# A change to a kernel

A Trainium2 kernel in raw Bass for eight cores. Each change is traced through the code before it is run; then its result is given, and at the end why.

## The inputs

From the reference program:

~~~python
kernel_name = 'mk_macaron_d1_jaxref_2048_daf3ff'
def setup_inputs(seed: int = 0):
    np.random.seed(seed)
    _w = jnp.asarray
    def _L0_attn_setup():
        import jax, jax.numpy as jnp
        import numpy as np
        HIDDEN = 2048
        NUM_HEADS = 16
        HEAD_DIM = 128
        BLOCK_SIZE = 64
        NUM_ACTIVE_BLOCKS = 4
        NEG_INF = -1e+30
        def _block_diagonal_additive_mask(seq_len: int) -> jnp.ndarray:
            bandwidth = NUM_ACTIVE_BLOCKS // 2
            bid = jnp.arange(seq_len) // BLOCK_SIZE
            active = jnp.abs(bid[:, None] - bid[None, :]) <= bandwidth
            return jnp.where(active, 0.0, NEG_INF).astype(jnp.float32)
        key = jax.random.key(seed)
        k0, k1, k2, k3, k4 = jax.random.split(key, 5)
        B, S = (2, 2048)
        scale = 1.0 / np.sqrt(HIDDEN)
        return {'hidden_states': jax.random.normal(k0, (B, S, HIDDEN), dtype=jnp.float32), 'Wq': jax.random.normal(k1, (HIDDEN, NUM_HEADS * HEAD_DIM), dtype=jnp.float32) * scale, 'Wk': jax.random.normal(k2, (HIDDEN, NUM_HEADS * HEAD_DIM), dtype=jnp.float32) * scale, 'Wv': jax.random.normal(k3, (HIDDEN, NUM_HEADS * HEAD_DIM), dtype=jnp.float32) * scale, 'Wo': jax.random.normal(k4, (NUM_HEADS * HEAD_DIM, HIDDEN), dtype=jnp.float32) * scale}
    _L0_attn_in = _L0_attn_setup()
    def _L0_ffn_setup():
        import jax, jax.numpy as jnp
        import numpy as np
        B, S, D, K, R = (4, 2048, 2048, 8, 64)
        key = jax.random.key(seed)
        ks = jax.random.split(key, 7)
        x = jax.random.normal(ks[0], (B, S, D), dtype=jnp.float32)
        U = jax.random.normal(ks[1], (K, D, R), dtype=jnp.float32) * 0.02
        V = jax.random.normal(ks[2], (K, R, D), dtype=jnp.float32) * 0.02
        W1 = jax.random.normal(ks[3], (D, D), dtype=jnp.float32) * 0.02
        b1 = jnp.zeros((D,), dtype=jnp.float32)
        W2 = jax.random.normal(ks[4], (D, K), dtype=jnp.float32) * 0.02
        b2 = jnp.zeros((K,), dtype=jnp.float32)
        return {'x': x, 'U': U, 'V': V, 'W1': W1, 'b1': b1, 'W2': W2, 'b2': b2}
    _L0_ffn_in = _L0_ffn_setup()
    _d = {
        "L0_attn_hidden_states": _L0_attn_in["hidden_states"],
        "L0_attn_Wq": _L0_attn_in["Wq"],
        "L0_attn_Wk": _L0_attn_in["Wk"],
        "L0_attn_Wv": _L0_attn_in["Wv"],
        "L0_attn_Wo": _L0_attn_in["Wo"],
        "L0_ffn_U": _L0_ffn_in["U"],
        "L0_ffn_V": _L0_ffn_in["V"],
        "L0_ffn_W1": _L0_ffn_in["W1"],
        "L0_ffn_b1": _L0_ffn_in["b1"],
        "L0_ffn_W2": _L0_ffn_in["W2"],
        "L0_ffn_b2": _L0_ffn_in["b2"],
    }
    _x0 = _d["L0_attn_hidden_states"]
    _d["L0_attn_hidden_states"] = jax.random.normal(jax.random.fold_in(jax.random.key(seed), 1), (4, 4096, 2048), dtype=_x0.dtype)
    del _x0
    return _d
~~~

## The kernel

This version passes the check below. Parts that the changes do not touch are left out, as marked.

~~~python
from collections import deque
from contextlib import ExitStack
import numpy as np
import ml_dtypes
import concourse.bass as bass
import concourse.mybir as mybir
from concourse.bass_utils import run_bass_kernel_spmd
F32 = mybir.dt.float32
BF16 = mybir.dt.bfloat16
AF = mybir.ActivationFunctionType
ALU = mybir.AluOpType
AX = mybir.AxisListType
BF = ml_dtypes.bfloat16
D = 2048
NT = 17
NQ = 16
NEG = -1.0e30
EPS = 1e-5
QSCALE = float(128 ** -0.5)
GROUPS = [(0, 3), (3, 2), (5, 3), (8, 3), (11, 3), (14, 3)]
QGROUPS = [(0, 3), (3, 2), (5, 3), (8, 3), (11, 3), (14, 2)]
NG = 6
GROUP_OF = {t: g for g, (a, n) in enumerate(GROUPS) for t in range(a, a + n)}
PAIRS = 8
class Signal:
    def __init__(self, h, name, known):
        self.h, self.name, self.n, self.at, self.known = h, name, 0, {}, known
    def mark(self, key, by=1):
        self.n += by
        self.at[key] = self.n
        return self.h, by
    def of(self, key):
        if self.known is None:
            return 1
        return self.known[self.name][key]
class Waiter:
    def __init__(self, e):
        self.e, self.seen = e, {}
    def wait_ge(self, sig, key):
        v = sig.of(key)
        if self.seen.get(sig.name, 0) < v:
            self.seen[sig.name] = v
            self.e.wait_ge(sig.h, v)
    def own(self, sig):
        if self.seen.get(sig.name, 0) < sig.n:
            self.seen[sig.name] = sig.n
            self.e.wait_ge(sig.h, sig.n)
def tiles(L, g):
    a, n = (GROUPS if L == "a" else QGROUPS)[g]
    return range(a, a + n)
def schedule():
    steps = []
    go = steps.append
    bank = {"at": 0, "of": 5, "last": [None] * 5}
    def r(evict):
        i = bank["at"]
        bank["at"] = (i + 1) % bank["of"]
        before, bank["last"][i] = bank["last"][i], evict
        return i, before
# ... lines 60 to 65 left out
    xslot = {}
# ... lines 67 to 69 left out
    def load_x(t, w1=None):
        s, before = xs.popleft()
        xslot[("a", t)] = s
        go(("load_x", t, s, before, w1))
    def ln_stats(k, L, ts, use):
        go(("ln_stats", k, L, tuple(ts), use))
    def ln_apply(k, L, i, t, use):
        n = xn[L]
        xn[L] = n + 1
        go(("ln_apply", k, L, i, t, use, n))
        return n
    def ln_turn(L, n, dst, g, w, i, t, use):
        for half in range(2):
            go(("ln_turn", L, n, half, dst, g, w, i, t, use, tb["n"]))
            tb["n"] += 1
    def w1(L, g, e):
        i, before = r(("act_h", (L, g, e)))
        s = hs[L]
        hs[L] += 1
        go(("w1", L, g, e, i, before))
        logits(L)
        go(("relu", L, g, e, i, s))
        lg_late[L] = (g, e, s)
    def logits(L):
        if lg_late[L] is not None:
            g, e, s = lg_late[L]
            lg_late[L] = None
            go(("logits", L, g, e, s, soft_at[0]))
    def softmax(L, g):
        soft.add((L, g))
        soft_at[0] = (L, g)
        go(("softmax", L, g))
# ... lines 102 to 105 left out
        def z(t, i):
            s = zs[L]
            zs[L] += 1
            go(("z", L, g, t, i, s))
            return s
        def zturn(t, s):
            k = zts[L]
            zts[L] += 1
            go(("zturn", L, g, t, s, tb["n"], k))
            tb["n"] += 1
            return k
# ... lines 117 to 136 left out
    def ln2_do(g, i):
        t = GROUPS[g][0] + i
        n = ln_apply(1, "a", i, t, "ln2")
        xs.append((xslot[("a", t)], t))
        return n
# ... lines 142 to 144 left out
        def begin():
            ln_stats(1, "a", tiles("a", g), "ln2")
            for i in range(min(2, n)):
                kept[i] = ln2_do(g, i)
        def one(i):
            def run():
                ln_turn("a", kept[i], "xn2s", g, n, i, GROUPS[g][0] + i, "ln2")
                if i == n - 1:
                    go(("store_xn2", g))
                if i == 0 and n == 3:
                    kept[2] = ln2_do(g, 2)
            return run
# ... lines 157 to 161 left out
        def begin():
            ln_stats(0, "a", tiles("a", g), "ln1")
            for i in range(min(2, n)):
                kept[i] = ln_apply(0, "a", i, a + i, "ln1")
        def one(i):
            def run():
                ln_turn("a", kept[i], "xnT", g, n, i, a + i, "ln1")
                if i == 0 and n == 3:
                    kept[2] = ln_apply(0, "a", 2, a + 2, "ln1")
            return run
# ... lines 172 to 215 left out
            def more_x(g=g):
                for t in tiles("a", g + 1):
                    if ("a", t) not in xslot:
                        load_x(t)
# ... lines 220 to 241 left out
    events = {}
# ... lines 243 to 247 left out
    def between():
        for f in events.pop(slot[0], []):
            f()
        slot[0] += 1
    def start_unit(k, pr, t):
        u = units[0]
        units[0] += 1
        events.setdefault(k + 4, []).append(lambda: go(("values", u, pr, t)))
        events.setdefault(k + 3, []).append(lambda: go(("turn", u, pr, t)))
        events.setdefault(k, []).append(lambda: go(("scores", u, pr, t)))
    ready_after = [(0, 2), (2, 4), (4, 7), (7, 10), (10, 13), (13, 16)]
    for pr in range(PAIRS):
# ... lines 260 to 284 left out
    loaded = set()
    def load_x1(t):
        s, *before = xc_free.popleft()
        xslot[("c", t)] = s
        loaded.add(t)
        go(("load_x1", t, s, tuple(before)))
    def wo(t, cg):
        i, before = r(("dve_x2", (t, cg)))
        go(("wo", t, cg, i, before))
    def store_x2(t):
        go(("store_x2", t))
        xc_free.append((xslot[("c", t)], "x2", t))
    go(("load_o", 0))
    for t in range(0, 3):
        load_x1(t)
    go(("load_o", 1))
    for t in range(3, 5):
        load_x1(t)
    for cg in range(4):
        for t in range(3):
# ... lines 305 to 343 left out
    def load_x2(t):
        s, *before = xc_free.popleft()
        xslot[("c", t)] = s
        go(("load_x2", t, s, tuple(before)))
# ... lines 348 to 351 left out
        def begin():
            ln_stats(0, "c", tiles("c", g), "ln3")
            for i in range(min(2, n)):
                kept[i] = ln_apply(0, "c", i, a + i, "ln3")
        def one(i):
            def run():
                ln_turn("c", kept[i], "xnT", g, n, i, a + i, "ln3")
                if i == 0 and n == 3:
                    kept[2] = ln_apply(0, "c", 2, a + 2, "ln3")
            return run
# ... lines 362 to 407 left out
def emit(known):
    nc = bass.Bass("TRN2", target_bir_lowering=False)
    steps, xslot, where, tb_first, n_units = schedule()
    dx = nc.dram_tensor("x", [NT * 128, D], F32, kind="ExternalInput")
    dw1 = nc.dram_tensor("w1", [D, D], F32, kind="ExternalInput")
    dwq = nc.dram_tensor("wq", [D, D], F32, kind="ExternalInput")
    dwk = nc.dram_tensor("wk", [D, D], F32, kind="ExternalInput")
    dwv = nc.dram_tensor("wv", [D, D], F32, kind="ExternalInput")
    dwo = nc.dram_tensor("wo", [D, D], F32, kind="ExternalInput")
    dvf = nc.dram_tensor("vflat", [D, 512], F32, kind="ExternalInput")
    duf = nc.dram_tensor("uflat", [512, D], F32, kind="ExternalInput")
    dw2 = nc.dram_tensor("w2p", [128, 128], F32, kind="ExternalInput")
    db1 = nc.dram_tensor("b1t", [128, 16], F32, kind="ExternalInput")
    db2 = nc.dram_tensor("b2b", [128, 8], F32, kind="ExternalInput")
    didb = nc.dram_tensor("d_idb", [128, 128], BF16, kind="ExternalInput")
    dy = nc.dram_tensor("y", [NQ * 128, D], F32, kind="ExternalOutput")
    x1d = nc.dram_tensor("x1d", [NQ * 128, D], F32, kind="Internal")
    x2d = nc.dram_tensor("x2d", [NQ * 128, D], F32, kind="Internal")
    xn2d = nc.dram_tensor("xn2d", [128, 16 * NT * 128], BF16, kind="Internal")
    od = nc.dram_tensor("od", [128, 16 * NQ * 128], BF16, kind="Internal")
    ctx = ExitStack()
    base = (nc.sbuf_base + 31) // 32 * 32
    def at(name, off, cols, dt):
        return nc.alloc_sbuf_tensor_at(name, [128, cols], dt, offset=base + off)
    def psum(name, cols):
        return ctx.enter_context(nc.psum_tensor(name, [128, cols], F32))
    sigs = {}
    def S(name):
        if name not in sigs:
            sigs[name] = Signal(ctx.enter_context(nc.semaphore(name)), name, known)
        return sigs[name]
    def view(t, off, *dims):
        return bass.AP(t, off, [[t.ap().ap[0][0], 128], *[list(d) for d in dims]])
    W1a = [at(f"W1a{s}", 16384 * s, 8192, BF16) for s in range(4)]
# ... lines 442 to 449 left out
    zTa = [at(f"zTa{s}", 205056 + 1024 * s, 512, BF16) for s in range(3)]
    xoff = [0, 12288, 20480, 32768, 45056, 57344]
    xn2T = [at(f"xn2T{g}", xoff[g], 16 * 128 * GROUPS[g][1], BF16) for g in range(NG)]
    Praw = [at(f"Praw{s}", 73728 + 3072 * s, 768, F32) for s in range(2)]
    Pn = [at(f"Pn{s}", 79872 + 1536 * s, 768, BF16) for s in range(2)]
    PTs = [at(f"PTs{s}", 82944 + 1536 * s, 768, BF16) for s in range(2)]
    ost = [at(f"ost{s}", 86016 + 1536 * s, 768, BF16) for s in range(3)]
    slab = [122880, 98304]
    wS = {(n, s): at(f"w{n}S{s}", slab[s] + 8192 * j, 4096, BF16)
          for j, n in enumerate("kqv") for s in range(2)}
    kqv = [147456, 173056]
    Kb = [at(f"Kb{s}", kqv[s], 2 * NT * 128, BF16) for s in range(2)]
    Vb = [at(f"Vb{s}", kqv[s] + 8704, NT * 256, BF16) for s in range(2)]
    Qb = [at(f"Qb{s}", kqv[s] + 17408, 2 * NQ * 128, BF16) for s in range(2)]
    woff = [122880, 0, 16384, 32768]
    Wo = [at(f"Wo{s}", woff[s], 8192, BF16) for s in range(4)]
    Ob = [at(f"Ob{s}", 147456 + 12288 * s, 16 * 384, BF16) for s in range(2)]
# ... lines 467 to 477 left out
    def tiny(name, cols, dt):
        size = cols * (4 if dt == F32 else 2)
        t = at(name, small[0], cols, dt)
        small[0] += (size + 31) // 32 * 32
        return t
# ... lines 483 to 485 left out
    idb = tiny("idb", 128, BF16)
# ... lines 487 to 490 left out
    exb = tiny("exb", 24, F32)
    alb = [tiny(f"alb{s}", 24, F32) for s in range(2)]
    smb = tiny("smb", 12, F32)
    att = [tiny(f"att{s}", 8, F32) for s in range(2)]
    R = [psum(f"R{i}", 512) for i in range(5)]
    pL = psum("pL", 512)
    pS = psum("pS", 1024)
    pT = pS.bitcast(BF16)
    pPT = pL.bitcast(BF16)
    X = {"a": Xa, "c": Xc}
    W1 = {"a": W1a, "c": W1c}
    V = {"a": Va, "c": Vc}
    U = {"a": Ua, "c": Uc}
# ... lines 504 to 508 left out
    def xbuf(L, t):
        return X[L][xslot[(L, t)]]
    def xnt(L, g):
        return xnT[L][g % 2] if L == "a" else xnT[L][where[g]]
    def w_cols(dram, col0, width):
        n = dram.shape[1]
        return bass.AP(dram, col0, [[n, 128], [128 * n, 16], [1, width]])
    def w_rows(dram, row0):
        return bass.AP(dram, row0 * D, [[D, 128], [128 * D, 4], [1, D]])
    def wcol(t, off, width):
        return view(t, off, (512, 16), (1, width))
    def unit(t):
        j0 = 1 if t == 0 else 0
        return j0, j0 * 128, 384 - j0 * 128
    last_unit = {}
    unit_of = {}
    for st in steps:
# ... lines 526 to 529 left out
    for st in steps:
        if st[0] == "v":
            last_v[st[1]][st[2]] = (st[1], st[2], st[3])
    soft_order = {L: [st[2] for st in steps if st[0] == "softmax" and st[1] == L] for L in "ac"}
    ost_of = {}
    for pr in range(PAIRS):
        for g in range(NG):
            ost_of[(pr, g)] = pr * NG + g
    before_c = {0: 4, 1: 5, 2: 0, 3: 1}
    def w1_key(e):
        return ("lo" if e % 4 < 2 else "hi", e // 4)
    def sync(e):
        sp = Waiter(e)
        for st in steps:
            kind = st[0]
            if kind == "load_x":
                _, t, s, before, w1 = st
                if before is not None:
                    sp.wait_ge(S("dve_xn"), ("ln2", before))
                    if before < NQ:
                        sp.wait_ge(S(f"x1_stored{s}"), before)
# ... lines 551 to 569 left out
            elif kind == "load_xn2T":
                _, g, after = st
                a, n = GROUPS[g]
                if after is None:
                    sp.wait_ge(S("pe_v"), last_v["a"][NG - 1])
                    sp.wait_ge(S("pe_w1"), ("a", NG - 1, 15))
                else:
                    sp.wait_ge(S("pe_w1"), ("a", NG - 1, after))
                sp.wait_ge(S(f"xn2_stored{g}"), g)
                e.dma_start(view(xn2T[g], 0, (n * 128, 16), (1, n * 128)),
                            bass.AP(xn2d, a * 128, [[16 * NT * 128, 128], [NT * 128, 16],
                                                    [1, n * 128]])).then_inc(
                    *S(f"xn2T_loaded{g}").mark(g, 16))
            elif kind == "values":
                _, u, pr, t = st
                g = GROUP_OF[t]
                a, n = QGROUPS[g]
                if t == a + n - 1:
                    o = ost_of[(pr, g)] % 3
                    sp.wait_ge(S("dve_o"), u)
                    dst = bass.AP(od, 2 * pr * NQ * 128 + a * 128,
                                  [[16 * NQ * 128, 128], [NQ * 128, 2], [1, n * 128]])
                    e.dma_start(dst, view(ost[o], 0, (n * 128, 2), (1, n * 128))).then_inc(
                        *S(f"o_stored{o}").mark((pr, g), 16))
            elif kind in ("load_x1", "load_x2"):
                _, t, s, before = st
                if before[0] == "proj":
                    sp.wait_ge(S("pe_proj"), before[1:])
                elif before[0] == "attention":
                    sp.wait_ge(S("pe_o"), n_units - 1)
                    for g in (3, 4, 5):
                        sp.wait_ge(S(f"o_stored{ost_of[(PAIRS - 1, g)] % 3}"), (PAIRS - 1, g))
                elif before[0] == "x2":
                    sp.wait_ge(S(f"x2_stored{s}"), before[1])
                else:
                    sp.wait_ge(S(f"y_stored{s}"), before[1])
                src = x1d if kind == "load_x1" else x2d
                if kind == "load_x1":
                    sp.wait_ge(S(f"x1_stored{xslot[('a', t)]}"), t)
                else:
                    sp.wait_ge(S(f"x2_stored{x2_slot[t]}"), t)
                e.dma_start(Xc[s][:, :], src[t * 128:(t + 1) * 128, :]).then_inc(
                    *S(f"xc_loaded{s}").mark((kind, t), 16))
            elif kind == "load_o":
                g = st[1]
                a, n = QGROUPS[g]
                if g < 2:
                    sp.wait_ge(S("pe_o"), last_unit[PAIRS - 2])
                else:
                    sp.wait_ge(S("pe_wo"), (sum(QGROUPS[g - 2]) - 1, 3))
                for pr in range(PAIRS):
                    sp.wait_ge(S(f"o_stored{ost_of[(pr, g)] % 3}"), (pr, g))
                e.dma_start(view(Ob[g % 2], 0, (n * 128, 16), (1, n * 128)),
                            bass.AP(od, a * 128, [[16 * NQ * 128, 128], [NQ * 128, 16],
                                                  [1, n * 128]])).then_inc(
                    *S(f"o_loaded{g % 2}").mark(g, 16))
            elif kind == "store_x2":
                t = st[1]
                s = x2_slot[t]
                sp.wait_ge(S("dve_x2"), (t, 3))
                e.dma_start(x2d[t * 128:(t + 1) * 128, :], Xc[s][:, :]).then_inc(
                    *S(f"x2_stored{s}").mark(t, 16))
            elif kind == "store":
                t = st[2]
                s = xslot[("c", t)]
                sp.wait_ge(S("dve_u"), ("c", t, 3))
                e.dma_start(dy[t * 128:(t + 1) * 128, :], Xc[s][:, :]).then_inc(
                    *S(f"y_stored{s}").mark(t, 16))
        for t in range(NQ):
            sp.wait_ge(S(f"y_stored{xslot[('c', t)]}"), t)
    def gpsimd(e):
        gp = Waiter(e)
        for st in steps:
# ... lines 643 to 656 left out
            elif kind == "slabs":
# ... lines 658 to 666 left out
                for n, src in (("k", dwk), ("q", dwq), ("v", dwv)):
                    e.dma_start(view(wS[(n, s)], 0, (256, 16), (1, 256)),
                                w_cols(src, pr * 256, 256)).then_inc(
                        *S(f"slab_{n}{s}").mark(pr, 16))
            elif kind == "load_wo":
                cg = st[1]
                gp.wait_ge(S("pe_proj"), (PAIRS - 2, 5) if cg == 0 else
                           (PAIRS - 1, {1: 1, 2: 2, 3: 4}[cg]))
                e.dma_start(wcol(Wo[cg], 0, 512), w_cols(dwo, cg * 512, 512)).then_inc(
                    *S(f"wo_loaded{cg}").mark(cg, 16))
            elif kind == "load_w1c":
                s = st[1]
                if s == 0:
                    gp.wait_ge(S("pe_o"), n_units - 1)
                    for g in (3, 4, 5):
                        gp.wait_ge(S(f"o_stored{ost_of[(PAIRS - 1, g)] % 3}"), (PAIRS - 1, g))
                else:
                    gp.wait_ge(S("pe_wo"), (NQ - 1, s - 1))
                e.dma_start(wcol(W1c[s], 0, 512), w_cols(dw1, s * 512, 512)).then_inc(
                    *S(f"w1_loaded_clo{s}").mark(s, 16))
            elif kind == "weights_c":
                gp.wait_ge(S("pe_wo"), (NQ - 1, 3))
                e.dma_start(wcol(Vc, 0, 512), w_cols(dvf, 0, 512)).then_inc(
                    *S("v_loaded_c").mark(0, 16))
                e.dma_start(view(Uc, 0, (D, 4), (1, D)), w_rows(duf, 0)).then_inc(
                    *S("u_loaded_c").mark(0, 16))
    def tensor(e):
        pe = Waiter(e)
        def turn_bank(n):
            if n == tb_first["last"] or n == tb_first["last"] + 1:
                pe.wait_ge(S("act_p"), (n_units - 1, 1))
            elif n >= 2:
                pe.wait_ge(S("act_turned"), ("n", n - 2))
            pe.wait_ge(S("const_idb"), 0)
        for st in steps:
# ... lines 702 to 714 left out
            elif kind == "w1":
# ... lines 716 to 725 left out
                for c in range(16):
                    ins = e.matmul(R[i][:, 0:w],
                                   W1[L][e1 // 4][:, c * 512 + (e1 % 4) * 128:
                                                  c * 512 + (e1 % 4 + 1) * 128],
                                   src[:, c * w:(c + 1) * w], start=(c == 0), stop=(c == 15))
                ins.then_inc(*S("pe_w1").mark((L, g, e1)))
            elif kind == "logits":
                _, L, g, e1, s, softmax_before = st
# ... lines 734 to 736 left out
                pe.wait_ge(S("w2_loaded"), 0)
                if softmax_before is not None:
                    pe.wait_ge(S("dve_logits"), softmax_before)
                if L == "c":
                    pe.wait_ge(S("dve_pt"), n_units - 1)
                second = 1 if L == "a" else 5
                for t in range(n):
                    ins = e.matmul(pL[:, col + t * 8: col + t * 8 + 8],
# ... lines 745 to 747 left out
                                   stop=(e1 == 15), skip_group_check=True)
                ins.then_inc(*S("pe_lg").mark((L, g, e1)))
                S("pe_lg").at[("h", L, s)] = S("pe_lg").n
            elif kind == "v":
# ... lines 752 to 804 left out
            elif kind == "scores":
                _, u, pr, t = st
                s = pr % 2
                j0, c0, w = unit(t)
                pe.wait_ge(S("act_kv"), ("k", pr, GROUP_OF[t + 1], 1))
                pe.wait_ge(S("dve_q"), ("q", pr, GROUP_OF[t], 1))
                if u:
                    pe.wait_ge(S("act_p"), (u - 1, 1))
                else:
                    pe.wait_ge(S("dve_mask"), 3)
                for h in range(2):
                    for half in range(2):
                        lo = max(c0, 64 * half)
                        hi = 320 + 64 * half
                        key = (t - 1) * 128 + lo
                        ins = e.matmul(
                            pS[64 * half:64 * half + 64, h * 512 + lo: h * 512 + hi],
                            Qb[s][:, h * NQ * 128 + t * 128 + 64 * half:
                                  h * NQ * 128 + t * 128 + 64 * half + 64],
                            Kb[s][:, h * NT * 128 + key: h * NT * 128 + key + hi - lo],
                            start=True, stop=True)
                ins.then_inc(*S("pe_s").mark(u))
            elif kind == "turn":
                _, u, pr, t = st
                b = u % 2
                j0, c0, w = unit(t)
                pe.wait_ge(S("dve_pn"), (u, 1))
                if u:
                    pe.wait_ge(S("dve_pt"), u - 1)
                else:
                    pe.wait_ge(S("dve_logits"), ("a", soft_order["a"][-1]))
                for h in range(2):
                    for j in range(j0, 3):
                        o = h * 384 + j * 128
                        ins = e.transpose(pPT[:, o:o + 128], Pn[b][:, o:o + 128], idb[:, :])
                ins.then_inc(*S("pe_pt").mark(u))
            elif kind == "values":
                _, u, pr, t = st
                s = pr % 2
                b = u % 2
                j0, c0, w = unit(t)
                g = GROUP_OF[t + 1]
                pe.wait_ge(S("dve_pt"), u)
                pe.wait_ge(S("dve_o") if u else S("dve_u"), u - 1 if u else o_bank_before)
                pe.wait_ge(S("act_kv"), ("v", pr, g, GROUPS[g][1] - 1))
                for h in range(2):
                    for j in range(j0, 3):
                        o = (t - 1 + j) * 256 + h * 128
                        ins = e.matmul(R[4][:, h * 128:(h + 1) * 128], Vb[s][:, o:o + 128],
                                       PTs[b][:, (h * 3 + j) * 128:(h * 3 + j + 1) * 128],
                                       start=(j == j0), stop=(j == 2))
                ins.then_inc(*S("pe_o").mark(u))
            elif kind == "wo":
                _, t, cg, i, before = st
                g = GROUP_OF[t]
                a, n = QGROUPS[g]
                w = n * 128
                pe.wait_ge(S(f"wo_loaded{cg}"), cg)
                pe.wait_ge(S(f"o_loaded{g % 2}"), g)
                pe.wait_ge(S(before[0]), before[1])
                for h in range(16):
                    ins = e.matmul(R[i][:, :],
                                   Ob[g % 2][:, h * w + (t - a) * 128: h * w + (t - a + 1) * 128],
                                   Wo[cg][:, h * 512:(h + 1) * 512],
                                   start=(h == 0), stop=(h == 15))
                ins.then_inc(*S("pe_wo").mark((t, cg)))
    def vector(e):
        dve = Waiter(e)
        for st in steps:
# ... lines 874 to 914 left out
                def three(t, off=0):
                    return view(t, off, (8, n), (1, 8))
                def wide(off):
                    return view(smb, off, (1, n), (0, 8))
# ... lines 919 to 923 left out
                e.tensor_reduce(m, three(lgb), AX.X, ALU.max).then_inc(*ch.mark("at"))
# ... lines 925 to 928 left out
                e.tensor_reduce(s, three(exb), AX.X, ALU.add).then_inc(*ch.mark("at"))
# ... lines 930 to 951 left out
            elif kind == "mask":
                n = tb_first["attention"] + 5
                dve.wait_ge(S("act_turned"), ("n", n))
                for q in range(4):
                    h, half = q // 2, q % 2
                    lo = h * 512 + (320 if half == 0 else 0)
                    e.memset(pS[64 * half:64 * half + 64, lo:lo + 64], NEG).then_inc(
                        *S("dve_mask").mark(q))
            elif kind == "proj" and st[1] == "q":
                _, pk, pr, g, k, i, before = st
                a, n = QGROUPS[g]
                o = k * NQ * 128 + a * 128
                w = n * 128
                dve.wait_ge(S("pe_proj"), (pk, pr, g, k))
                e.tensor_scalar_mul(Qb[pr % 2][:, o:o + w], R[i][:, 0:w], QSCALE).then_inc(
                    *S("dve_q").mark((pk, pr, g, k)))
            elif kind == "scores":
                _, u, pr, t = st
                b = u % 2
                j0, c0, w = unit(t)
                a = att[b]
                dve.wait_ge(S("pe_s"), u)
                e.reduce_max(a[:, 0:2], view(pS, c0, (512, 2), (1, w)), AX.X, negate=True).then_inc(
                    *S("dve_max").mark(u))
                dve.wait_ge(S("act_p"), (u, 1))
                e.reciprocal(a[:, 4:6], a[:, 2:4]).then_inc(*S("dve_rs").mark(u))
                dve.own(S("dve_rs"))
                if u >= 2:
                    dve.wait_ge(S("pe_pt"), u - 2)
                for h in range(2):
                    e.tensor_scalar_mul(Pn[b][:, h * 384 + c0:(h + 1) * 384],
                                        Praw[b][:, h * 384 + c0:(h + 1) * 384],
                                        a[:, 4 + h:5 + h]).then_inc(*S("dve_pn").mark((u, h)))
            elif kind == "turn":
                _, u, pr, t = st
                b = u % 2
                j0, c0, w = unit(t)
                dve.wait_ge(S("pe_pt"), u)
                if u >= 2:
                    dve.wait_ge(S("pe_o"), u - 2)
                if j0:
                    out, src = (view(x, 128, (384, 2), (1, 256)) for x in (PTs[b], pPT))
                else:
                    out, src = PTs[b][:, :], pPT[:, 0:768]
                e.tensor_copy(out, src).then_inc(*S("dve_pt").mark(u))
            elif kind == "values":
                _, u, pr, t = st
                g = GROUP_OF[t]
                a, n = QGROUPS[g]
                q = ost_of[(pr, g)]
                dve.wait_ge(S("pe_o"), u)
                if q >= 3:
                    dve.wait_ge(S(f"o_stored{q % 3}"), ((q - 3) // NG, (q - 3) % NG))
                e.tensor_copy(view(ost[q % 3], (t - a) * 128, (n * 128, 2), (1, 128)),
                              view(R[4], 0, (128, 2), (1, 128))).then_inc(*S("dve_o").mark(u))
            elif kind == "wo":
                _, t, cg, i, before = st
                s = x2_slot[t]
                xs = Xc[s][:, cg * 512:(cg + 1) * 512]
                dve.wait_ge(S(f"xc_loaded{s}"), ("load_x1", t))
                dve.wait_ge(S("pe_wo"), (t, cg))
                e.tensor_add(xs, xs, R[i][:, :]).then_inc(*S("dve_x2").mark((t, cg)))
    def scalar(e):
        act = Waiter(e)
        for name, dst, src in (("b1", b1T, db1), ("b2", B2b, db2), ("idb", idb, didb)):
            e.dma_start(dst[:, :], src[:, :]).then_inc(*S("const_" + name).mark(0, 16))
        for st in steps:
            kind = st[0]
# ... lines 1020 to 1065 left out
            elif kind == "proj" and st[1] != "q":
# ... lines 1067 to 1070 left out
                if pk == "k":
# ... lines 1072 to 1074 left out
                    else:
                        act.wait_ge(S("xn2_stored5"), 5)
                    o = k * NT * 128 + a * 128
                    e.copy(Kb[pr % 2][:, o:o + w], R[i][:, 0:w]).then_inc(
                        *S("act_kv").mark((pk, pr, g, k)))
                else:
                    t = a + k
                    e.copy(Vb[pr % 2][:, t * 256:(t + 1) * 256], R[i][:, 0:256]).then_inc(
                        *S("act_kv").mark((pk, pr, g, k)))
            elif kind == "scores":
                _, u, pr, t = st
                b = u % 2
                j0, c0, w = unit(t)
                a = att[b]
                act.wait_ge(S("dve_max"), u)
                if u >= 2:
                    act.wait_ge(S("dve_pn"), (u - 2, 1))
                for h in range(2):
                    e.activation(Praw[b][:, h * 384 + c0:(h + 1) * 384],
                                 pS[:, h * 512 + c0: h * 512 + 384], AF.Exp, bias=a[:, h:h + 1],
                                 accum_out=a[:, 2 + h:3 + h]).then_inc(*S("act_p").mark((u, h)))
    x2_slot = {}
    x2_again = set()
    for st in steps:
# ... lines 1099 to 1103 left out
    for st in steps:
# ... lines 1105 to 1114 left out
def build_nc():
    known = emit(None)[1]
    return emit(known)[0]
def _host_inputs(L0_attn_hidden_states, L0_attn_Wq, L0_attn_Wk, L0_attn_Wv,
# ... lines 1119 to 1126 left out
    U = np.asarray(L0_ffn_U, dtype=np.float32)
    V = np.asarray(L0_ffn_V, dtype=np.float32)
# ... lines 1129 to 1136 left out
    idb = np.eye(128, dtype=BF)
# ... lines 1138 to 1141 left out
        b, half = core // 2, core % 2
# ... lines 1143 to 1147 left out
_NC_CACHE = {}
def kernel(**inputs):
    in_maps = _host_inputs(**inputs)
    if "nc" not in _NC_CACHE:
        _NC_CACHE["nc"] = build_nc()
    nc = _NC_CACHE["nc"]
    res = run_bass_kernel_spmd(nc, in_maps, core_ids=list(range(8)))
    y = np.empty((4, 4096, D), dtype=np.float32)
    for core in range(8):
        b, half = core // 2, core % 2
        part = res.results[core]["y"]
        y[b, half * 2048:(half + 1) * 2048] = part if half == 0 else part[::-1]
    return y
~~~

## The check

Each version is built for the chip and then run in the instruction-level simulator with its race detector on. The run must end, and the outputs must be finite and agree with the reference within bounds. A version can fail by a data race, a semaphore race, a deadlock, NaN or inf, wrong values, a read of memory that it has not written, or a refusal by the build. The simulator fills memory that was never written with NaN and refuses most reads of bytes that still belong to an earlier tile.

## Change 1, to the kernel above

~~~diff
--- before.py
+++ after.py
@@ -252,8 +252,8 @@
     def start_unit(k, pr, t):
         u = units[0]
         units[0] += 1
+        events.setdefault(k + 6, []).append(lambda: go(("store_o", u, pr, t)))
         events.setdefault(k + 4, []).append(lambda: go(("values", u, pr, t)))
-        events.setdefault(k + 3, []).append(lambda: go(("turn", u, pr, t)))
         events.setdefault(k, []).append(lambda: go(("scores", u, pr, t)))
     ready_after = [(0, 2), (2, 4), (4, 7), (7, 10), (10, 13), (13, 16)]
     for pr in range(PAIRS):
@@ -294,11 +294,9 @@
     def store_x2(t):
         go(("store_x2", t))
         xc_free.append((xslot[("c", t)], "x2", t))
-    go(("load_o", 0))
-    for t in range(0, 3):
-        load_x1(t)
-    go(("load_o", 1))
-    for t in range(3, 5):
+    for g in (0, 1):
+        go(("load_o", g))
+    for t in range(0, 5):
         load_x1(t)
     for cg in range(4):
         for t in range(3):
@@ -424,7 +422,7 @@
     x1d = nc.dram_tensor("x1d", [NQ * 128, D], F32, kind="Internal")
     x2d = nc.dram_tensor("x2d", [NQ * 128, D], F32, kind="Internal")
     xn2d = nc.dram_tensor("xn2d", [128, 16 * NT * 128], BF16, kind="Internal")
-    od = nc.dram_tensor("od", [128, 16 * NQ * 128], BF16, kind="Internal")
+    od = nc.dram_tensor("od", [NQ * 128, D], BF16, kind="Internal")
     ctx = ExitStack()
     base = (nc.sbuf_base + 31) // 32 * 32
     def at(name, off, cols, dt):
@@ -450,10 +448,9 @@
     zTa = [at(f"zTa{s}", 205056 + 1024 * s, 512, BF16) for s in range(3)]
     xoff = [0, 12288, 20480, 32768, 45056, 57344]
     xn2T = [at(f"xn2T{g}", xoff[g], 16 * 128 * GROUPS[g][1], BF16) for g in range(NG)]
-    Praw = [at(f"Praw{s}", 73728 + 3072 * s, 768, F32) for s in range(2)]
-    Pn = [at(f"Pn{s}", 79872 + 1536 * s, 768, BF16) for s in range(2)]
-    PTs = [at(f"PTs{s}", 82944 + 1536 * s, 768, BF16) for s in range(2)]
-    ost = [at(f"ost{s}", 86016 + 1536 * s, 768, BF16) for s in range(3)]
+    P = [at(f"P{s}", 73728 + 1536 * s, 768, BF16) for s in range(3)]
+    PT = [at(f"PT{s}", 78336 + 1536 * s, 768, BF16) for s in range(3)]
+    ost = [at(f"ost{s}", 82944 + 512 * s, 256, BF16) for s in range(4)]
     slab = [122880, 98304]
     wS = {(n, s): at(f"w{n}S{s}", slab[s] + 8192 * j, 4096, BF16)
           for j, n in enumerate("kqv") for s in range(2)}
@@ -491,12 +488,11 @@
     exb = tiny("exb", 24, F32)
     alb = [tiny(f"alb{s}", 24, F32) for s in range(2)]
     smb = tiny("smb", 12, F32)
-    att = [tiny(f"att{s}", 8, F32) for s in range(2)]
+    att = [tiny(f"att{s}", 8, F32) for s in range(8)]
     R = [psum(f"R{i}", 512) for i in range(5)]
     pL = psum("pL", 512)
     pS = psum("pS", 1024)
     pT = pS.bitcast(BF16)
-    pPT = pL.bitcast(BF16)
     X = {"a": Xa, "c": Xc}
     W1 = {"a": W1a, "c": W1c}
     V = {"a": Va, "c": Vc}
@@ -531,10 +527,9 @@
         if st[0] == "v":
             last_v[st[1]][st[2]] = (st[1], st[2], st[3])
     soft_order = {L: [st[2] for st in steps if st[0] == "softmax" and st[1] == L] for L in "ac"}
-    ost_of = {}
-    for pr in range(PAIRS):
-        for g in range(NG):
-            ost_of[(pr, g)] = pr * NG + g
+    def o_stores(t):
+        u = unit_of[(PAIRS - 1, t)]
+        return [(f"o_stored{v % 4}", v) for v in range(u - 3, u + 1)]
     before_c = {0: 4, 1: 5, 2: 0, 3: 1}
     def w1_key(e):
         return ("lo" if e % 4 < 2 else "hi", e // 4)
@@ -580,25 +575,27 @@
                             bass.AP(xn2d, a * 128, [[16 * NT * 128, 128], [NT * 128, 16],
                                                     [1, n * 128]])).then_inc(
                     *S(f"xn2T_loaded{g}").mark(g, 16))
-            elif kind == "values":
+            elif kind == "scores":
                 _, u, pr, t = st
-                g = GROUP_OF[t]
-                a, n = QGROUPS[g]
-                if t == a + n - 1:
-                    o = ost_of[(pr, g)] % 3
-                    sp.wait_ge(S("dve_o"), u)
-                    dst = bass.AP(od, 2 * pr * NQ * 128 + a * 128,
-                                  [[16 * NQ * 128, 128], [NQ * 128, 2], [1, n * 128]])
-                    e.dma_start(dst, view(ost[o], 0, (n * 128, 2), (1, n * 128))).then_inc(
-                        *S(f"o_stored{o}").mark((pr, g), 16))
+                sp.wait_ge(S("act_p"), (u, 1))
+                if u >= 3:
+                    sp.wait_ge(S("pe_o"), u - 3)
+                e.dma_start_transpose(view(PT[u % 3], 0, (128, 6), (1, 128)),
+                                      P[u % 3][:, :]).then_inc(
+                    *S(f"p_turned{u % 3}").mark(u, 16))
+            elif kind == "store_o":
+                _, u, pr, t = st
+                sp.wait_ge(S("dve_o"), u)
+                e.dma_start(od[t * 128:(t + 1) * 128, pr * 256:(pr + 1) * 256],
+                            ost[u % 4][:, :]).then_inc(*S(f"o_stored{u % 4}").mark(u, 16))
             elif kind in ("load_x1", "load_x2"):
                 _, t, s, before = st
                 if before[0] == "proj":
                     sp.wait_ge(S("pe_proj"), before[1:])
                 elif before[0] == "attention":
                     sp.wait_ge(S("pe_o"), n_units - 1)
-                    for g in (3, 4, 5):
-                        sp.wait_ge(S(f"o_stored{ost_of[(PAIRS - 1, g)] % 3}"), (PAIRS - 1, g))
+                    for name, u in o_stores(NQ - 1):
+                        sp.wait_ge(S(name), u)
                 elif before[0] == "x2":
                     sp.wait_ge(S(f"x2_stored{s}"), before[1])
                 else:
@@ -617,12 +614,13 @@
                     sp.wait_ge(S("pe_o"), last_unit[PAIRS - 2])
                 else:
                     sp.wait_ge(S("pe_wo"), (sum(QGROUPS[g - 2]) - 1, 3))
-                for pr in range(PAIRS):
-                    sp.wait_ge(S(f"o_stored{ost_of[(pr, g)] % 3}"), (pr, g))
-                e.dma_start(view(Ob[g % 2], 0, (n * 128, 16), (1, n * 128)),
-                            bass.AP(od, a * 128, [[16 * NQ * 128, 128], [NQ * 128, 16],
-                                                  [1, n * 128]])).then_inc(
-                    *S(f"o_loaded{g % 2}").mark(g, 16))
+                for name, u in o_stores(a + n - 1):
+                    sp.wait_ge(S(name), u)
+                for i in range(n):
+                    e.dma_start_transpose(
+                        view(Ob[g % 2], i * 128, (n * 128, 16), (1, 128)),
+                        od[(a + i) * 128:(a + i + 1) * 128, :]).then_inc(
+                        *S(f"o_loaded{g % 2}{i}").mark((g, i), 16))
             elif kind == "store_x2":
                 t = st[1]
                 s = x2_slot[t]
@@ -678,8 +676,8 @@
                 s = st[1]
                 if s == 0:
                     gp.wait_ge(S("pe_o"), n_units - 1)
-                    for g in (3, 4, 5):
-                        gp.wait_ge(S(f"o_stored{ost_of[(PAIRS - 1, g)] % 3}"), (PAIRS - 1, g))
+                    for name, u in o_stores(NQ - 1):
+                        gp.wait_ge(S(name), u)
                 else:
                     gp.wait_ge(S("pe_wo"), (NQ - 1, s - 1))
                 e.dma_start(wcol(W1c[s], 0, 512), w_cols(dw1, s * 512, 512)).then_inc(
@@ -737,8 +735,6 @@
                 pe.wait_ge(S("w2_loaded"), 0)
                 if softmax_before is not None:
                     pe.wait_ge(S("dve_logits"), softmax_before)
-                if L == "c":
-                    pe.wait_ge(S("dve_pt"), n_units - 1)
                 second = 1 if L == "a" else 5
                 for t in range(n):
                     ins = e.matmul(pL[:, col + t * 8: col + t * 8 + 8],
@@ -813,46 +809,32 @@
                 else:
                     pe.wait_ge(S("dve_mask"), 3)
                 for h in range(2):
-                    for half in range(2):
-                        lo = max(c0, 64 * half)
-                        hi = 320 + 64 * half
-                        key = (t - 1) * 128 + lo
-                        ins = e.matmul(
-                            pS[64 * half:64 * half + 64, h * 512 + lo: h * 512 + hi],
-                            Qb[s][:, h * NQ * 128 + t * 128 + 64 * half:
-                                  h * NQ * 128 + t * 128 + 64 * half + 64],
-                            Kb[s][:, h * NT * 128 + key: h * NT * 128 + key + hi - lo],
-                            start=True, stop=True)
+                    qo = h * NQ * 128 + t * 128
+                    ko = h * NT * 128 + (t - 1) * 128
+                    lo = max(c0, 64)
+                    e.matmul(pS[:, h * 512 + lo: h * 512 + 320], Qb[s][:, qo:qo + 128],
+                             Kb[s][:, ko + lo: ko + 320], start=True, stop=True)
+                    if t:
+                        e.matmul(pS[0:64, h * 512: h * 512 + 64], Qb[s][:, qo:qo + 64],
+                                 Kb[s][:, ko: ko + 64], start=True, stop=True)
+                    ins = e.matmul(pS[64:128, h * 512 + 320: h * 512 + 384],
+                                   Qb[s][:, qo + 64:qo + 128],
+                                   Kb[s][:, ko + 320: ko + 384], start=True, stop=True)
                 ins.then_inc(*S("pe_s").mark(u))
-            elif kind == "turn":
-                _, u, pr, t = st
-                b = u % 2
-                j0, c0, w = unit(t)
-                pe.wait_ge(S("dve_pn"), (u, 1))
-                if u:
-                    pe.wait_ge(S("dve_pt"), u - 1)
-                else:
-                    pe.wait_ge(S("dve_logits"), ("a", soft_order["a"][-1]))
-                for h in range(2):
-                    for j in range(j0, 3):
-                        o = h * 384 + j * 128
-                        ins = e.transpose(pPT[:, o:o + 128], Pn[b][:, o:o + 128], idb[:, :])
-                ins.then_inc(*S("pe_pt").mark(u))
             elif kind == "values":
                 _, u, pr, t = st
                 s = pr % 2
-                b = u % 2
                 j0, c0, w = unit(t)
                 g = GROUP_OF[t + 1]
-                pe.wait_ge(S("dve_pt"), u)
+                pe.wait_ge(S(f"p_turned{u % 3}"), u)
                 pe.wait_ge(S("dve_o") if u else S("dve_u"), u - 1 if u else o_bank_before)
                 pe.wait_ge(S("act_kv"), ("v", pr, g, GROUPS[g][1] - 1))
                 for h in range(2):
                     for j in range(j0, 3):
                         o = (t - 1 + j) * 256 + h * 128
-                        ins = e.matmul(R[4][:, h * 128:(h + 1) * 128], Vb[s][:, o:o + 128],
-                                       PTs[b][:, (h * 3 + j) * 128:(h * 3 + j + 1) * 128],
-                                       start=(j == j0), stop=(j == 2))
+                        ins = e.matmul(R[4][:, h * 128:(h + 1) * 128],
+                                       PT[u % 3][:, (h * 3 + j) * 128:(h * 3 + j + 1) * 128],
+                                       Vb[s][:, o:o + 128], start=(j == j0), stop=(j == 2))
                 ins.then_inc(*S("pe_o").mark(u))
             elif kind == "wo":
                 _, t, cg, i, before = st
@@ -860,7 +842,7 @@
                 a, n = QGROUPS[g]
                 w = n * 128
                 pe.wait_ge(S(f"wo_loaded{cg}"), cg)
-                pe.wait_ge(S(f"o_loaded{g % 2}"), g)
+                pe.wait_ge(S(f"o_loaded{g % 2}{t - a}"), (g, t - a))
                 pe.wait_ge(S(before[0]), before[1])
                 for h in range(16):
                     ins = e.matmul(R[i][:, :],
@@ -957,6 +939,8 @@
                     lo = h * 512 + (320 if half == 0 else 0)
                     e.memset(pS[64 * half:64 * half + 64, lo:lo + 64], NEG).then_inc(
                         *S("dve_mask").mark(q))
+                for b in range(3):
+                    e.memset(P[b][:, :], 0.0).then_inc(*S("dve_mask").mark(("P", b)))
             elif kind == "proj" and st[1] == "q":
                 _, pk, pr, g, k, i, before = st
                 a, n = QGROUPS[g]
@@ -967,43 +951,23 @@
                     *S("dve_q").mark((pk, pr, g, k)))
             elif kind == "scores":
                 _, u, pr, t = st
-                b = u % 2
                 j0, c0, w = unit(t)
-                a = att[b]
+                a = att[u % 8]
                 dve.wait_ge(S("pe_s"), u)
                 e.reduce_max(a[:, 0:2], view(pS, c0, (512, 2), (1, w)), AX.X, negate=True).then_inc(
                     *S("dve_max").mark(u))
+            elif kind == "values":
+                _, u, pr, t = st
+                a = att[u % 8]
                 dve.wait_ge(S("act_p"), (u, 1))
                 e.reciprocal(a[:, 4:6], a[:, 2:4]).then_inc(*S("dve_rs").mark(u))
+                dve.wait_ge(S("pe_o"), u)
+                if u >= 4:
+                    dve.wait_ge(S(f"o_stored{u % 4}"), u - 4)
                 dve.own(S("dve_rs"))
-                if u >= 2:
-                    dve.wait_ge(S("pe_pt"), u - 2)
-                for h in range(2):
-                    e.tensor_scalar_mul(Pn[b][:, h * 384 + c0:(h + 1) * 384],
-                                        Praw[b][:, h * 384 + c0:(h + 1) * 384],
-                                        a[:, 4 + h:5 + h]).then_inc(*S("dve_pn").mark((u, h)))
-            elif kind == "turn":
-                _, u, pr, t = st
-                b = u % 2
-                j0, c0, w = unit(t)
-                dve.wait_ge(S("pe_pt"), u)
-                if u >= 2:
-                    dve.wait_ge(S("pe_o"), u - 2)
-                if j0:
-                    out, src = (view(x, 128, (384, 2), (1, 256)) for x in (PTs[b], pPT))
-                else:
-                    out, src = PTs[b][:, :], pPT[:, 0:768]
-                e.tensor_copy(out, src).then_inc(*S("dve_pt").mark(u))
-            elif kind == "values":
-                _, u, pr, t = st
-                g = GROUP_OF[t]
-                a, n = QGROUPS[g]
-                q = ost_of[(pr, g)]
-                dve.wait_ge(S("pe_o"), u)
-                if q >= 3:
-                    dve.wait_ge(S(f"o_stored{q % 3}"), ((q - 3) // NG, (q - 3) % NG))
-                e.tensor_copy(view(ost[q % 3], (t - a) * 128, (n * 128, 2), (1, 128)),
-                              view(R[4], 0, (128, 2), (1, 128))).then_inc(*S("dve_o").mark(u))
+                e.tensor_mul(view(ost[u % 4], 0, (128, 2), (1, 128)),
+                             view(R[4], 0, (128, 2), (1, 128)),
+                             view(a, 4, (1, 2), (0, 128))).then_inc(*S("dve_o").mark(u))
             elif kind == "wo":
                 _, t, cg, i, before = st
                 s = x2_slot[t]
@@ -1083,14 +1047,15 @@
                         *S("act_kv").mark((pk, pr, g, k)))
             elif kind == "scores":
                 _, u, pr, t = st
-                b = u % 2
                 j0, c0, w = unit(t)
-                a = att[b]
+                a = att[u % 8]
                 act.wait_ge(S("dve_max"), u)
-                if u >= 2:
-                    act.wait_ge(S("dve_pn"), (u - 2, 1))
+                if u >= 3:
+                    act.wait_ge(S(f"p_turned{u % 3}"), u - 3)
+                else:
+                    act.wait_ge(S("dve_mask"), ("P", u))
                 for h in range(2):
-                    e.activation(Praw[b][:, h * 384 + c0:(h + 1) * 384],
+                    e.activation(P[u % 3][:, h * 384 + c0:(h + 1) * 384],
                                  pS[:, h * 512 + c0: h * 512 + 384], AF.Exp, bias=a[:, h:h + 1],
                                  accum_out=a[:, 2 + h:3 + h]).then_inc(*S("act_p").mark((u, h)))
     x2_slot = {}
~~~

### Trace

1. The diff, in order.
- `start_unit`: the `turn` event goes; `store_o` is added at k+6.
- `load_o` 0 and 1 now precede `load_x1` 0..4.
- `od` becomes [2048 tokens, 2048] BF16.
- `Praw`, `Pn`, `PTs`, `ost` become `P`×3, `PT`×3, `ost`×4; `att` grows from 2 to 8; `pPT` goes.
- `ost_of` becomes `o_stores`.
- sync: DMA transpose P→PT at `scores`, `store_o`, transposing `load_o`, new waits in `load_x1`.
- gpsimd: `load_w1c` uses `o_stores`.
- tensor: `dve_pt` wait leaves `logits`; scores matmuls regrouped; `turn` removed; `values` operands swapped; `o_loaded` is per tile.
- vector: memset of `P`, reciprocal moved to `values`, `tensor_mul` replaces the copy. scalar: exp writes `P`.

2. Space. `P` covers 73728..78336, `PT` 78336..82944, `ost` 82944..84992. The old group ended at 90624, so no new bytes are claimed. Each offset is a multiple of 32. `att` adds 6×32 = 192 bytes, a small growth.

3. Slots and order within `events`. Could three P slots and a blocking sync queue deadlock? Spacing of units sits in left-out lines, but the passing code bounds it. The old DVE at scores u waited for `pe_pt` u-2; that PE turn waited for `dve_pt` u-3, a DVE step at k(u-3)+3. So k(u) ≥ k(u-3)+3, with the earlier unit appended first on a tie; otherwise the old code would hang. New: sync at scores u waits for `pe_o` u-3, which may be one slot ahead. PE values u-3 needs `p_turned` u-3 (already issued by sync) and `dve_o` u-4. DVE values u-4 needs `o_stored` u-8, stored at k(u-8)+6. As k(u) ≥ k(u-6)+6 ≥ k(u-8)+6, and a tie lists the older event first, that store precedes the blocked sync step. No cycle among these. Where in pair 0 sync issues a load is in left-out lines.

4. First trips of P. u=0,1,2 use slots 0,1,2. ACT waits `dve_mask` ("P",u), values 5, 6, 7 after four mask marks. For t=0, c0=128, so exp writes columns 128:384 and 512:768; the transpose reads all 768. The rest holds zeros from `e.memset(P[b][:, :], 0.0)`, so nothing unwritten is read. u=3 waits `p_turned0` for key 0 before rewriting slot 0. At the last unit 127, slot 1 waits for key 124. Later t=0 units leave stale finite columns in chunk j=0, which `range(j0, 3)` skips.

5. Does the memset hit a phase-a buffer that is still in use? It now runs at `mask`, earlier than the old first write by ACT. DVE first waits for `act_turned` at `tb_first["attention"] + 5`. `xn2T[5]` ends at 69632 and its load waits for `pe_v`, which suggests V weights around 65536. The turns awaited seem to be the last ln2 group's, whose input follows all v and u matmuls, and TensorE matmuls complete in program order (the Trainium skill's TensorE page). The allocations of phase a are partly left out, so their exact bytes cannot be listed.

6. PT. Sync waits `act_p` (u,1) and, from u=3, `pe_o` u-3; PE waits the whole 16 of `p_turned{u%3}`. Each semaphore has one transfer in flight, because the next exp into that slot waits for it. The intermediate-count hazard between two DMAs does not arise.

7. Legality of the transposes. Source and destination are BF16, the destination is SBUF, the partition count is 128 and the starts are 32-byte aligned. The issuer is SP, so HWDGE. The Trainium skill's DMA page warns of corruption with two transposing streams; every printed transpose is on sync, a single stream. Output [128,6,128] from input [128,768] gives out[p,j,q] = P[q, 128j+p], the expected block form.

8. Scores. For t≥1 the first matmul writes columns 64:320 on all partitions, the second 0:64 on rows 0..63, the third 320:384 on rows 64..127. The memset masks hold rows 0..63 at 320:384 and rows 64..127 at 0:64. For t=0, lo=128 and the second is skipped; the reduce starts at c0=128. Coverage equals the old one. Each matmul is a group of its own, so bits cleared by `start=True` do no harm. PE waits for `act_p` u-1, which follows `dve_max` u-1, so no PSUM collision.

9. Values. lhsT is PT [keys, queries], rhs is V [keys, 128], giving [query, head dim]. Chunk h*3+j matches P columns h*384+128j, and V tile t-1+j. Group h=0 finishes before the `start` of h=1 clears bits in the R[4] bank. The 1/sum now scales per query partition, which is algebraically equal to scaling P first. `tensor_mul` has one PSUM input and one SBUF broadcast input; the output is BF16 in SBUF. Legal.

10. `att`. The reciprocal is RAW-guarded by `dve.own(S("dve_rs"))`. Reuse at u+8: k(u+8) ≥ k(u)+6, after values u at k(u)+4, so DVE has read the sums and waited `act_p` u. ACT writes sums for u+8 only after `dve_max` u+8, later in the DVE's FIFO.

11. `ost` and `od`. DVE waits `o_stored` u-4 before rewriting a slot. Stores fill columns pr*256..+256, so eight pairs fill 2048. `o_stores(t)` names units u-3..u, one per semaphore; cumulative counts with one store in flight per slot cover every earlier unit. For t=2 of the last pair, units 111..114 are named, 111 belonging to pair 6: harmless. `load_o` then gives Ob[p, h, q] = od[q, 128h+p], the old layout. `o_loaded{g%2}{i}` keys (g,i) match `wo`'s (g, t-a); reuse waits `pe_wo` of g-2.

12. Removed waits. `dve_pt` in c logits guarded the pPT alias of pL, now gone; `softmax_before` still orders DVE's read. The start flags of `logits` are left out, as are `unit_of`'s fill and the loop that drains `events` to k+6.

13. Weighing. No printed line leads to a fault. The riskiest new access is the SBUF-to-SBUF transpose of `P[u % 3]` into `PT[u % 3]`, closed by `sp.wait_ge(S("pe_o"), u - 3)` and by ACT's wait on `p_turned{u%3}`. What remains is the left-out drain of events and the earlier memset. A pass is forecast.

Verdict before the run: it passes the check (chance of passing: 77 in 100).

### Result

The version passed the check. It also gave the right result on a Trainium2 chip.

## Why change 1 passed

A near version failed with a semaphore race:

~~~text
SemaphoreRace: SP (I-882) increments semaphore 143:o_loaded0 from 16 to 32 and is not ordered after PE (I-16081)'s wait for it >= 16, which can be met by SP (I-877) (incremented it to 16) and also by this update: on hardware the wait may pass after either.
~~~

From that version to this one:

~~~diff
--- before.py
+++ after.py
@@ -621,5 +621,5 @@
                         view(Ob[g % 2], i * 128, (n * 128, 16), (1, 128)),
                         od[(a + i) * 128:(a + i + 1) * 128, :]).then_inc(
-                        *S(f"o_loaded{i}").mark((g, i), 16))
+                        *S(f"o_loaded{g % 2}{i}").mark((g, i), 16))
             elif kind == "store_x2":
                 t = st[1]
@@ -843,5 +843,5 @@
                 w = n * 128
                 pe.wait_ge(S(f"wo_loaded{cg}"), cg)
-                pe.wait_ge(S(f"o_loaded{t - a}"), (g, t - a))
+                pe.wait_ge(S(f"o_loaded{g % 2}{t - a}"), (g, t - a))
                 pe.wait_ge(S(before[0]), before[1])
                 for h in range(16):
@@ -940,5 +940,4 @@
                     e.memset(pS[64 * half:64 * half + 64, lo:lo + 64], NEG).then_inc(
                         *S("dve_mask").mark(q))
-                dve.wait_ge(S(f"x1_stored{xslot[('a', 15)]}"), 15)
                 for b in range(3):
                     e.memset(P[b][:, :], 0.0).then_inc(*S("dve_mask").mark(("P", b)))
~~~

The easiest place to break was the transposing `load_o`. Each group now issues one DMA per tile, and groups 0 and 1 are issued back to back: both wait only for `pe_o` of `last_unit[PAIRS - 2]` and for stores, so no `wo` matmul stands between them.

In the near version both groups marked `o_loaded{i}`. Tile 0 of group 0 and tile 0 of group 1 therefore raised one semaphore, to 16 and to 32. PE's wait for 16, made for group 0, could be met by group 1's transfer. This is the message's pair: SP I-877 and I-882 against PE I-16081. On a chip, PE could then have read a partly loaded `Ob[0]` (not run).

Here `*S(f"o_loaded{g % 2}{i}").mark((g, i), 16)` and the matching PE wait give the two groups separate semaphores. The next sharer is group g+2. For group 2, SP first waits for `pe_wo` (2, 3), which PE marks after its waits on group 0's loads, so that increment is ordered after the wait.

The deciding rule comes from the message and the code. The Trainium skill's DMA page agrees: each in-flight slot needs its own semaphore, because engine completions of two DMAs can fill one count.

The trace in hindsight. Step 11 decided the case: it matched `o_loaded{g%2}{i}` on both sides and closed reuse by `pe_wo` of g-2, though it did not say that groups 0 and 1 are in flight together, and step 13 named the P-to-PT transpose as riskiest instead. Recounted: `P`, `PT` and `ost` end at 78336, 82944 and 84992; the memset marks are 5, 6, 7; unit 127 uses slot 1; t=2 of the last pair names units 111 to 114.

Steps 3, 5 and 12 leaned on left-out lines, and step 11 on unit numbering that is not printed. The pass settles that the queue drains without deadlock, that the early memset meets no reported race, and that the event tail is emitted; the chip gave the right result.

To carry over. When one load is split into several DMAs, or loads are moved next to each other, list which transfers can be in flight together on each semaphore, and check that the next increment is ordered after the consumer's wait, for instance by waiting for something the consumer does after it, or after the increments which that wait counts.
